# Four-stage hybrid block (chunked attention, MoE feed-forward, 16-head attention, MoE feed-forward) in raw Bass with hand-placed semaphores

A Trainium2 kernel in raw Bass, reviewed for correctness before it was run.

## The reference

~~~python
import numpy as np
import jax
import jax.numpy as jnp
def _softmax(x, axis=-1):
    return jax.nn.softmax(x, axis=axis)
def _gelu(x):
    return jax.nn.gelu(x, approximate=True)
def _silu(x):
    return jax.nn.silu(x)
def _sigmoid(x):
    return jax.nn.sigmoid(x)
def _layernorm(x, axis=-1, eps=1e-05):
    m = jnp.mean(x, axis=axis, keepdims=True)
    v = jnp.var(x, axis=axis, keepdims=True)
    return (x - m) / jnp.sqrt(v + eps)
def _scatter_add(tgt, idx, src, axis=0):
    return tgt.at[idx].add(src)
def _segment_sum(src, seg, n):
    return jax.ops.segment_sum(src, seg, n)
kernel_name = 'mk_hybrid_d1_jaxref_r8_991441'
def setup_inputs(seed: int=0):
    np.random.seed(seed)
    _w = jnp.asarray
    def _L0_attn_a_setup():
        import jax, jax.numpy as jnp
        import numpy as np
        B, S, E = (4, 512, 128)
        CHUNK = 32
        key = jax.random.key(seed)
        ks = jax.random.split(key, 9)
        sd = 1.0 / np.sqrt(E)
        x = jax.random.normal(ks[0], (B, S, E), dtype=jnp.float32)
        Wq = jax.random.normal(ks[1], (E, E), dtype=jnp.float32) * sd
        Wk = jax.random.normal(ks[2], (E, E), dtype=jnp.float32) * sd
        Wv = jax.random.normal(ks[3], (E, E), dtype=jnp.float32) * sd
        Wo = jax.random.normal(ks[4], (E, E), dtype=jnp.float32) * sd
        bq = jax.random.normal(ks[5], (E,), dtype=jnp.float32) * 0.01
        bk = jax.random.normal(ks[6], (E,), dtype=jnp.float32) * 0.01
        bv = jax.random.normal(ks[7], (E,), dtype=jnp.float32) * 0.01
        bo = jax.random.normal(ks[8], (E,), dtype=jnp.float32) * 0.01
        return {'x': x, 'Wq': Wq, 'bq': bq, 'Wk': Wk, 'bk': bk, 'Wv': Wv, 'bv': bv, 'Wo': Wo, 'bo': bo}
    _L0_attn_a_in = _L0_attn_a_setup()
    def _L0_attn_b_setup():
        import jax, jax.numpy as jnp
        import numpy as np
        EMBED_DIM = 128
        NUM_HEADS = 16
        HEAD_DIM = EMBED_DIM // NUM_HEADS
        BATCH = 2
        SEQ = 256
        key = jax.random.key(seed)
        k1, k2, k3, k4, k5 = jax.random.split(key, 5)
        scale_in = 1.0 / np.sqrt(EMBED_DIM)
        return {'x': jax.random.normal(k1, (BATCH, SEQ, EMBED_DIM), dtype=jnp.float32), 'head_mask': jnp.ones((NUM_HEADS,), dtype=jnp.float32), 'qkv_w': jax.random.normal(k2, (3 * EMBED_DIM, EMBED_DIM), dtype=jnp.float32) * scale_in, 'qkv_b': jax.random.normal(k3, (3 * EMBED_DIM,), dtype=jnp.float32) * 0.02, 'fc_w': jax.random.normal(k4, (EMBED_DIM, EMBED_DIM), dtype=jnp.float32) * scale_in, 'fc_b': jax.random.normal(k5, (EMBED_DIM,), dtype=jnp.float32) * 0.02}
    _L0_attn_b_in = _L0_attn_b_setup()
    def _L0_ffn_setup():
        import jax, jax.numpy as jnp
        import numpy as np
        B, L, D = (2, 128, 128)
        HID, E, K = (256, 8, 2)
        key = jax.random.key(seed)
        ks = jax.random.split(key, 4)
        std = 0.02
        return {'x': jax.random.normal(ks[0], (B, L, D), dtype=jnp.float32), 'router_scale': jnp.ones((D,), dtype=jnp.float32), 'router_w': jax.random.normal(ks[1], (D, E), dtype=jnp.float32) * std, 'gating_w': jax.random.normal(ks[2], (E, 2, HID, D), dtype=jnp.float32) * std, 'linear_w': jax.random.normal(ks[3], (E, HID, D), dtype=jnp.float32) * std, 'per_expert_scale': jnp.ones((E,), dtype=jnp.float32)}
    _L0_ffn_in = _L0_ffn_setup()
    _d = {'L0_attn_a_x': _L0_attn_a_in['x'], 'L0_attn_a_Wq': _L0_attn_a_in['Wq'], 'L0_attn_a_bq': _L0_attn_a_in['bq'], 'L0_attn_a_Wk': _L0_attn_a_in['Wk'], 'L0_attn_a_bk': _L0_attn_a_in['bk'], 'L0_attn_a_Wv': _L0_attn_a_in['Wv'], 'L0_attn_a_bv': _L0_attn_a_in['bv'], 'L0_attn_a_Wo': _L0_attn_a_in['Wo'], 'L0_attn_a_bo': _L0_attn_a_in['bo'], 'L0_attn_b_head_mask': _L0_attn_b_in['head_mask'], 'L0_attn_b_qkv_w': _L0_attn_b_in['qkv_w'], 'L0_attn_b_qkv_b': _L0_attn_b_in['qkv_b'], 'L0_attn_b_fc_w': _L0_attn_b_in['fc_w'], 'L0_attn_b_fc_b': _L0_attn_b_in['fc_b'], 'L0_ffn_router_scale': _L0_ffn_in['router_scale'], 'L0_ffn_router_w': _L0_ffn_in['router_w'], 'L0_ffn_gating_w': _L0_ffn_in['gating_w'], 'L0_ffn_linear_w': _L0_ffn_in['linear_w'], 'L0_ffn_per_expert_scale': _L0_ffn_in['per_expert_scale']}
    _x0 = _d['L0_attn_a_x']
    _d['L0_attn_a_x'] = jax.random.normal(jax.random.fold_in(jax.random.key(seed), 1), (8, 512, 128), dtype=_x0.dtype)
    del _x0
    return _d
def reference(L0_attn_a_x, L0_attn_a_Wq, L0_attn_a_bq, L0_attn_a_Wk, L0_attn_a_bk, L0_attn_a_Wv, L0_attn_a_bv, L0_attn_a_Wo, L0_attn_a_bo, L0_attn_b_head_mask, L0_attn_b_qkv_w, L0_attn_b_qkv_b, L0_attn_b_fc_w, L0_attn_b_fc_b, L0_ffn_router_scale, L0_ffn_router_w, L0_ffn_gating_w, L0_ffn_linear_w, L0_ffn_per_expert_scale):
    def _L0_attn_a_ref(x, Wq, bq, Wk, bk, Wv, bv, Wo, bo):
        import jax, jax.numpy as jnp
        import numpy as np
        B, S, E = (4, 512, 128)
        CHUNK = 32
        b, s, e = x.shape
        nc = s // CHUNK
        scale = 1.0 / jnp.sqrt(jnp.asarray(e, x.dtype))
        Q = (x @ Wq + bq).reshape(b, nc, CHUNK, e)
        K = (x @ Wk + bk).reshape(b, nc, CHUNK, e)
        V = (x @ Wv + bv).reshape(b, nc, CHUNK, e)
        local_scores = jnp.einsum('bnqe,bnke->bnqk', Q, K) * scale
        local = jnp.einsum('bnqk,bnke->bnqe', jax.nn.softmax(local_scores, axis=-1), V)
        cross_scores = jnp.einsum('bnqe,bmke->bnmqk', Q, K) * scale
        cross = jnp.einsum('bnmqk,bnke->bnqe', jax.nn.softmax(cross_scores, axis=-1), V)
        combined = (local + cross).reshape(b, s, e)
        return combined @ Wo + bo
    def _L0_attn_b_ref(x, head_mask, qkv_w, qkv_b, fc_w, fc_b):
        import jax, jax.numpy as jnp
        import numpy as np
        EMBED_DIM = 128
        NUM_HEADS = 16
        HEAD_DIM = EMBED_DIM // NUM_HEADS
        BATCH = 2
        SEQ = 256
        N, S, D = x.shape
        H, hd = (NUM_HEADS, HEAD_DIM)
        qkv = jnp.einsum('nsd,ed->nse', x, qkv_w) + qkv_b
        qkv = qkv.reshape(N, S, H, 3, hd).transpose(3, 0, 2, 1, 4)
        q, k, v = (qkv[0], qkv[1], qkv[2])
        hm = head_mask.reshape(1, H, 1, 1)
        q = q * hm
        k = k * hm
        v = v * hm
        energy = jnp.einsum('nhqd,nhkd->nhqk', q, k)
        attention = jax.nn.softmax(energy / jnp.sqrt(jnp.float32(hd)), axis=-1)
        out = jnp.einsum('nhqk,nhkd->nhqd', attention, v)
        out = out.transpose(0, 2, 1, 3).reshape(N, S, H * hd)
        out = jnp.einsum('nsd,ed->nse', out, fc_w) + fc_b
        return out
    def _L0_ffn_ref(x, router_scale, router_w, gating_w, linear_w, per_expert_scale):
        import jax, jax.numpy as jnp
        import numpy as np
        B, L, D = (2, 128, 128)
        HID, E, K = (256, 8, 2)
        d = x.shape[-1]
        var = jnp.mean(jnp.square(x), axis=-1, keepdims=True)
        r_in = x * jax.lax.rsqrt(var + 1e-06)
        r_in = r_in * jax.lax.rsqrt(jnp.array(d, dtype=r_in.dtype)) * router_scale
        logits = jnp.dot(r_in, router_w).astype(jnp.float32)
        probs = jax.nn.softmax(logits, axis=-1)
        _, top_k_idx = jax.lax.top_k(logits, K)
        indicator = jax.nn.one_hot(top_k_idx, probs.shape[-1], dtype=probs.dtype)
        gate_weights = indicator.sum(axis=-2) * probs
        renorm = jnp.sum(gate_weights, axis=-1, keepdims=True)
        renorm = jnp.where(renorm > 0.0, renorm, 1.0)
        weights = probs / renorm
        top_k_w = jnp.take_along_axis(weights, top_k_idx, axis=-1)
        combine = jnp.einsum('blke,blk->ble', indicator, top_k_w)
        combine = combine * per_expert_scale
        gate0 = jnp.einsum('bld,ehd->bleh', x, gating_w[:, 0])
        gate1 = jnp.einsum('bld,ehd->bleh', x, gating_w[:, 1])
        act = jax.nn.gelu(gate0) * gate1
        out = jnp.einsum('bleh,ehd,ble->bld', act, linear_w, combine)
        return out.astype(x.dtype)
    x = L0_attn_a_x
    x = x + _L0_attn_a_ref(_layernorm(x, axis=-1), L0_attn_a_Wq, L0_attn_a_bq, L0_attn_a_Wk, L0_attn_a_bk, L0_attn_a_Wv, L0_attn_a_bv, L0_attn_a_Wo, L0_attn_a_bo)
    x = x + _L0_ffn_ref(_layernorm(x, axis=-1), L0_ffn_router_scale, L0_ffn_router_w, L0_ffn_gating_w, L0_ffn_linear_w, L0_ffn_per_expert_scale)
    x = x + _L0_attn_b_ref(_layernorm(x, axis=-1), L0_attn_b_head_mask, L0_attn_b_qkv_w, L0_attn_b_qkv_b, L0_attn_b_fc_w, L0_attn_b_fc_b)
    x = x + _L0_ffn_ref(_layernorm(x, axis=-1), L0_ffn_router_scale, L0_ffn_router_w, L0_ffn_gating_w, L0_ffn_linear_w, L0_ffn_per_expert_scale)
    return x
_drawn_inputs = setup_inputs
def setup_inputs(seed=0):
    import zlib
    import numpy as np
    out = dict(_drawn_inputs(seed))
    spreads = {'L0_ffn_router_scale': (1.0, 0.6), 'L0_ffn_per_expert_scale': (1.0, 0.6)}
    factors = {'L0_attn_a_bq': 8.0,
     'L0_attn_a_bk': 8.0,
     'L0_attn_a_bo': 8.0,
     'L0_attn_b_qkv_b': 8.0,
     'L0_attn_b_fc_b': 8.0,
     'L0_ffn_router_w': 8.0,
     'L0_ffn_gating_w': 8.0,
     'L0_ffn_linear_w': 8.0}
    for name, (base, spread) in spreads.items():
        noise = np.random.default_rng([zlib.crc32(name.encode()), seed]).standard_normal(out[name].shape)
        drawn = base * np.exp(spread * noise) if base else spread * noise
        out[name] = jnp.asarray(drawn.astype(out[name].dtype))
    for name, factor in factors.items():
        out[name] = (out[name] * factor).astype(out[name].dtype)
    return out
~~~

## The kernel

A first version; none has passed the check yet.

The kernel keeps the residual for all eight batches in SBUF and runs chunked attention plus routing, the expert feed-forward, 16-head attention plus routing, and the feed-forward again. Each engine has its own program, and monotonic semaphores order the engines against each other. The expert products, the 16-head score products and the max-row placement run in float32r, with operands split into high and low parts to keep near-fp32 accuracy. Large buffers are shared between phases so that everything fits in SBUF.

~~~python
import concourse.bass as bass
from concourse import mybir
from concourse.alu_op_type import AluOpType as ALU
from contextlib import ExitStack
ACT = mybir.ActivationFunctionType
AX = mybir.AxisListType
F32 = mybir.dt.float32
F32R = mybir.dt.float32r
U32 = mybir.dt.uint32
P = 128
B = 8
T = 4
S = P * T
CHUNK = 32
NC = S // CHUNK
H, HD = 16, 8
G = 4
GH = H // G
NE, HID = 8, 256
UNITS = NE * HID // P
ONE = 24
SCALE_A = float(P) ** -0.5
SCALE_B = float(HD) ** -0.5
AHEAD = 2
ACTS = 4
EBUFS = 4
N_CONST = 18
LN_LINKS, ROUTE_LINKS = 1, 17
def build(nc, d, out, stages=4):
    with ExitStack() as ctx:
        def sb(name, shape, dt=F32):
            return ctx.enter_context(nc.sbuf_tensor(name, shape, dt))
        def sem(name):
            return ctx.enter_context(nc.semaphore(name))
        banks = ctx.enter_context(nc.psum_tensor("banks", [P, 8, S], F32))
        bank = [banks[:, n, :] for n in range(8)]
        KEY_BANKS = (2, 4)
        res = sb("res", [P, B * T, P])
        xh, xl = sb("xh", [P, B * S], F32R), sb("xl", [P, B * S], F32R)
        combt = sb("combt", [2 * NE, S], F32R)
        combc = sb("combc", [P, T, 2 * NE])
        comb16 = sb("comb16", [P, B * T, 2 * NE])
        wq, wk, wv, wo = (sb(n, [P, P]) for n in ("wq", "wk", "wv", "wo"))
        wqb, wkb, wvb, wfc = (sb(n, [P, P]) for n in ("wqb", "wkb", "wvb", "wfc"))
        cols = sb("cols", [P, 8])
        rows = sb("rows", [P, 5, P])
        rw, rws = sb("rw", [P, NE]), sb("rws", [P, NE])
        pes = sb("pes", [P, NE])
        ident = sb("ident", [P, P])
        identr = sb("identr", [P, P], F32R)
        own = sb("own", [P, T, NC])
        block_mask = sb("block_mask", [P, T, CHUNK])
        iota = sb("iota", [P, NE])
        placer = sb("placer", [P, 4, G, P], F32R)
        pickr = sb("pickr", [2 * NE, NE, P], F32R)
        wstage = sb("wstage", [P, 3 * UNITS * P])
        wh, wl = sb("wh", [P, 3 * UNITS * P], F32R), sb("wl", [P, 3 * UNITS * P], F32R)
        stat = sb("stat", [P, T, 6])
        mv = sb("mv", [P, T, 2])
        rstd = sb("rstd", [P, T])
        xn = sb("xn", [P, T, P])
        xt = sb("xt", [P, S])
        rs = sb("rs", [P, T])
        consts = sb("consts", [P, 3, T])
        lg, lgn, ex8, sel, sel2, comb = (sb(n, [P, T, NE]) for n in ("lg", "lgn", "ex8", "sel", "sel2", "comb"))
        top = sb("top", [P, T, NE])
        topi = sb("topi", [P, T, NE], U32)
        topf = sb("topf", [P, T, 2])
        tot, ren, low0, rec1 = (sb(n, [P, T]) for n in ("tot", "ren", "low0", "rec1"))
        combh = sb("combh", [P, T, NE], F32R)
        qt, kt = sb("qt", [P, S]), sb("kt", [P, S])
        v = sb("v", [P, T, P])
        nmax = sb("nmax", [P, T, NC])
        tsum = sb("tsum", [P, T, NC])
        wgt = sb("wgt", [P, T, NC])
        shifted = sb("shifted", [P, T, S])
        expd = sb("expd", [P, T, S])
        place = expd[:, :, :].rearrange("p a (g q) -> p a g q", g=G)
        pick = shifted[0:2 * NE, 0:2, :].rearrange("p a (e q) -> p (a e) q", q=P)
        attn = sb("attn", [P, T, CHUNK])
        abd = sb("abd", [P, T, P])
        tcol = sb("tcol", [P, S])
        ccol = sb("ccol", [P, S])
        qv, kv = qt, kt
        qh, ql = sb("qh", [P, S], F32R), sb("ql", [P, S], F32R)
        pair = sb("pair", [P, 2 * ACTS, S], F32R)
        qp, kp = pair[:, 0:G, :], pair[:, G:2 * G, :]
        qpm = sb("qpm", [P, 2, S], F32R)
        kh, kl = qpm[:, 0, :], qpm[:, 1, :]
        nm = sb("nm", [P, T, GH])
        mpad = sb("mpad", [P, T, GH, 32], F32R)
        va = wstage[:, 2 * UNITS * P:].rearrange("p (t h c) -> p t h c", t=T, h=H)
        eb = wstage[:, 0:2 * UNITS * P].rearrange("p (n s) -> p n s", s=2 * S)
        rden = sb("rden", [P, T, GH])
        on = abd
        ov = tcol
        gel, prod = expd[:, 0:2, :], expd[:, 2:4, :]
        act = shifted
        acth, actl = pair[:, 0:ACTS, :], pair[:, ACTS:2 * ACTS, :]
        ocol = ccol
        names = """x_loaded w_loaded ffw_loaded consts_ready passed mv_ready rstd_ready pool_link half_ready rs_ready rws_ready wh_ready wl_ready
            link normed xt_ps xt_ready bias_added
            q_ps qt_ready v_ready s_ps shift_done exp_done wgt_ready weighted attn_ready abd_ready abd_ps
            abdt_ready c_ps ct_ready o_ps res_a
            normed2 xt2_ps xt2_ready xr_ready logit_ps lgn_ready ex8_ready comb_ready comb_ps combt_ready
            combc_ready gates gel_done prod_done cb_ps act_done acth_done actl_done down ocol_ready ot_ps res_f
            bnormed bxt_ps bxt_ready bqkv_ps qv_ready qh_ready ql_ready va_ready kp_ps kp_ready qp_ps qp_ready
            sc_ps sc_max mpad_ready qpm_ps qpm_ready st_ps st_exp pv_done ov_ready on_ps on_ready ont_ps
            ont_ready fc_ps res_b stored zeroed""".split()
        m = {n: sem(n) for n in names}
        block = ctx.enter_context(nc.Block())
        def tile(i, t):
            return res[:, bass.ds(i * T + t, 1), :].rearrange("p a d -> p (a d)")
        def batch(i):
            return res[:, bass.ds(i * T, T), :]
        def over_tiles(ap2):
            return ap2.unsqueeze(1).to_broadcast([P, T, P])
        @block.sync
        def _(sp):
            x_rows = d["x"].rearrange("(b t p) e -> b p t e", t=T, p=P)
            sp.dma_start(batch(0), x_rows[0]).then_inc(m["x_loaded"], 16)
            with sp.Fori(1, B) as i:
                sp.wait_ge(m["x_loaded"], i * 16)
                sp.dma_start(batch(i), x_rows[bass.ds(i, 1)].rearrange("b p t e -> p (b t) e")).then_inc(m["x_loaded"], 16)
            o_rows = out.rearrange("(b t p) e -> b p t e", t=T, p=P)
            n_res = {1: "res_a", 2: "res_f", 3: "res_b", 4: "res_f"}[stages]
            with sp.Fori(0, B) as i:
                sp.wait_ge(m[n_res], i + 1 + (B if stages == 4 else 0))
                sp.dma_start(o_rows[bass.ds(i, 1)].rearrange("b p t e -> p (b t) e"), batch(i)).then_inc(m["stored"], 16)
            sp.wait_ge(m["stored"], 16 * B)
        @block.vector
        def _(dve):
            link_at = [0]
            def chain(i, per, base):
                k = [0]
                def link(ins, alone=False):
                    ins.then_inc(m["link"], 1)
                    k[0] += 1
                    dve.wait_ge(m["link"], i * per + base + k[0])
                    if alone:
                        dve.sem_inc(m["passed"], 1)
                return link, k
            def layer_norm(i, order, link, done):
                dve.sem_inc(m["passed"], 1)
                for t in range(T):
                    last = dve.bn_stats(stat[:, t, :], tile(i, t))
                link(last, alone=True)
                for t in range(T):
                    last = dve.bn_aggr(mv[:, t, :], stat[:, t, :])
                last.then_inc(m["mv_ready"], 1)
                dve.wait_ge(m["rstd_ready"], order + 1)
                for t in range(T):
                    last = dve.tensor_scalar(xn[:, t, :], tile(i, t), mv[:, t, 0:1], rstd[:, t:t + 1],
                                             ALU.subtract, ALU.mult)
                last.then_inc(m[done], 1)
            def route(i, n, link):
                layer_norm(i, 2 * n + 1, link, "normed2")
                dve.wait_ge(m["rs_ready"], n + 1)
                dve.wait_ge(m["logit_ps"], n + 1)
                link(dve.tensor_tensor(lg[:, :, :], bank[4][:, 0:T * NE].rearrange("p (t e) -> p t e", e=NE),
                                       rs[:, :].unsqueeze(2).to_broadcast([P, T, NE]), ALU.mult), alone=True)
                for t in range(T):
                    last = dve.max(top[:, t, :], lg[:, t, :])
                link(last)
                dve.tensor_tensor(lgn[:, :, :], lg[:, :, :], top[:, :, 0:1].to_broadcast([P, T, NE]),
                                  ALU.subtract).then_inc(m["lgn_ready"], 1)
                for t in range(T):
                    last = dve.max_index(topi[:, t, :], top[:, t, :], lg[:, t, :])
                link(last)
                link(dve.tensor_copy(topf[:, :, :], topi[:, :, 0:2]))
                iota_t = iota[:, :].unsqueeze(1).to_broadcast([P, T, NE])
                dve.tensor_tensor(sel[:, :, :], iota_t, topf[:, :, 0:1].to_broadcast([P, T, NE]), ALU.is_equal)
                link(dve.tensor_tensor(sel2[:, :, :], iota_t, topf[:, :, 1:2].to_broadcast([P, T, NE]), ALU.is_equal))
                link(dve.tensor_tensor(sel[:, :, :], sel[:, :, :], sel2[:, :, :], ALU.add))
                dve.wait_ge(m["ex8_ready"], n + 1)
                link(dve.tensor_reduce(tot[:, :], ex8[:, :, :], AX.X, ALU.add))
                link(dve.reciprocal(rec1[:, :], tot[:, :]))
                link(dve.tensor_tensor(comb[:, :, :], ex8[:, :, :], rec1[:, :].unsqueeze(2).to_broadcast([P, T, NE]), ALU.mult))
                link(dve.tensor_tensor(comb[:, :, :], comb[:, :, :], sel[:, :, :], ALU.mult))
                link(dve.tensor_reduce(ren[:, :], comb[:, :, :], AX.X, ALU.add))
                link(dve.tensor_scalar(low0[:, :], ren[:, :], 0.0, None, ALU.is_le))
                link(dve.tensor_tensor(ren[:, :], ren[:, :], low0[:, :], ALU.max))
                link(dve.reciprocal(rec1[:, :], ren[:, :]))
                link(dve.tensor_tensor(comb[:, :, :], comb[:, :, :], rec1[:, :].unsqueeze(2).to_broadcast([P, T, NE]), ALU.mult))
                link(dve.tensor_tensor(comb[:, :, :], comb[:, :, :], pes[:, :].unsqueeze(1).to_broadcast([P, T, NE]), ALU.mult))
                link(dve.tensor_copy(combh[:, :, :], comb[:, :, :]))
                dve.tensor_copy(comb16[:, bass.ds(i * T, T), 0:NE], combh[:, :, :])
                dve.tensor_tensor(comb16[:, bass.ds(i * T, T), NE:2 * NE], comb[:, :, :], combh[:, :, :], ALU.subtract).then_inc(m["comb_ready"], 1)
            dve.wait_ge(m["w_loaded"], 16 * N_CONST)
            dve.tensor_copy(identr[:, :], ident[:, :])
            dve.tensor_copy(placer[:, :, :, :], place[:, :, :, :])
            dve.tensor_copy(pickr[:, :, :], pick[:, :, :])
            dve.memset(mpad[:, :, :, :].rearrange("p t h c -> p (t h c)").bitcast(F32), 0.0).then_inc(m["consts_ready"], 1)
            dve.tensor_scalar(rws[:, :], rw[:, :], cols[:, 5:6], SCALE_A, ALU.mult, ALU.mult).then_inc(m["rws_ready"], 1)
            A_LINKS = 3 * T + LN_LINKS * 2 + ROUTE_LINKS
            with dve.Fori(0, B) as i:
                link, k = chain(i, A_LINKS, 0)
                dve.wait_ge(m["x_loaded"], i * 16 + 16)
                layer_norm(i, 2 * i, link, "normed")
                dve.wait_ge(m["q_ps"], i * 3 + 3)
                dve.tensor_tensor(v[:, :, :], bank[3][:, :].rearrange("p (t e) -> p t e", e=P), over_tiles(rows[:, 0, :]),
                                  ALU.add).then_inc(m["v_ready"], 1)
                def shift(t):
                    dve.wait_ge(m["s_ps"], i * T + t + 1)
                    scores = bank[4 + t][:, :].rearrange("p (m k) -> p m k", k=CHUNK)
                    link(dve.tensor_reduce(nmax[:, t, :], scores, AX.X, ALU.max, negate=True))
                    dve.tensor_tensor(shifted[:, t, :].rearrange("p (m k) -> p m k", k=CHUNK), scores,
                                      nmax[:, t, :].unsqueeze(2).to_broadcast([P, NC, CHUNK]), ALU.add).then_inc(m["shift_done"], 1)
                def weigh(t):
                    dve.wait_ge(m["exp_done"], i * T + t + 1)
                    link(dve.tensor_reduce(tsum[:, t, :], expd[:, t, :].rearrange("p (m k) -> p m k", k=CHUNK), AX.X, ALU.add))
                    link(dve.reciprocal(tsum[:, t, :], tsum[:, t, :]))
                    dve.tensor_tensor(wgt[:, t, :], tsum[:, t, :], own[:, t, :], ALU.mult).then_inc(m["wgt_ready"], 1)
                def collect(t):
                    dve.wait_ge(m["weighted"], i * T + t + 1)
                    dve.tensor_reduce(attn[:, t, :], shifted[:, t, :].rearrange("p (m k) -> p k m", k=CHUNK), AX.X,
                                      ALU.add).then_inc(m["attn_ready"], 1)
                for step, t in ((shift, 0), (shift, 1), (weigh, 0), (shift, 2), (weigh, 1), (collect, 0), (shift, 3),
                                (weigh, 2), (collect, 1), (weigh, 3), (collect, 2), (collect, 3)):
                    step(t)
                dve.wait_ge(m["o_ps"], i + 1)
                dve.wait_ge(m["bias_added"], i + 1)
                dve.tensor_tensor(batch(i), batch(i), bank[2][:, :].rearrange("p (t e) -> p t e", e=P),
                                  ALU.add).then_inc(m["res_a"], 1)
                dve.wait_ge(m["res_a"], i + 1)
                route(i, i, link)
                assert k[0] == A_LINKS, k[0]
            link_base = B * A_LINKS
            dve.wait_ge(m["wh_ready"], 1)
            dve.tensor_tensor(wl[:, :], wstage[:, :], wh[:, :], ALU.subtract).then_inc(m["wl_ready"], 1)
            dve.wait_ge(m["wl_ready"], 1)
            dve.memset(wstage[:, 2 * UNITS * P:], 0.0).then_inc(m["zeroed"], 1)
            dve.wait_ge(m["zeroed"], 1)
            dve.memset(va[:, :, :, HD:HD + 1], 1.0)
            def feed_forward(first):
                with dve.Fori(first, first + B) as n:
                    i = n - first
                    def gate(u):
                        dve.wait_ge(m["gel_done"], n * UNITS + u + 1)
                        if u % 2 == 0:
                            dve.wait_ge(m["cb_ps"], n * NE + u // 2 + 1)
                        dve.tensor_tensor(prod[:, u % 2, :], bank[2 + u % 2][:, :], gel[:, u % 2, :], ALU.mult).then_inc(m["prod_done"], 1)
                        dve.wait_ge(m["prod_done"], n * UNITS + u + 1)
                        if u >= ACTS:
                            dve.wait_ge(m["actl_done"], n * UNITS + u - ACTS + 1)
                        dve.tensor_tensor(act[:, u % ACTS, :], bank[4 + (u // 2) % 2][:, :], prod[:, u % 2, :], ALU.mult).then_inc(m["act_done"], 1)
                    for u in range(UNITS):
                        gate(u)
                    dve.wait_ge(m["ot_ps"], n + 1)
                    dve.tensor_tensor(batch(i), batch(i), bank[7][:, :].rearrange("p (t e) -> p t e", e=P),
                                      ALU.add).then_inc(m["res_f"], 1)
            if stages >= 2:
                feed_forward(0)
            if stages >= 3:
                B_LINKS = LN_LINKS * 2 + ROUTE_LINKS + 1 + 2 * G
                with dve.Fori(0, B) as i:
                    link, k = chain(i, B_LINKS, link_base)
                    layer_norm(i, 2 * (i + B), link, "bnormed")
                    dve.wait_ge(m["bqkv_ps"], i * 3 + 1)
                    dve.tensor_scalar(qv[:, :], bank[1][:, :], cols[:, 2:3], cols[:, 4:5], ALU.add, ALU.mult).then_inc(m["qv_ready"], 1)
                    dve.wait_ge(m["bqkv_ps"], i * 3 + 2)
                    dve.tensor_scalar(kv[:, :], bank[2][:, :], cols[:, 3:4], cols[:, 4:5], ALU.add, ALU.mult).then_inc(m["qv_ready"], 1)
                    dve.wait_ge(m["bqkv_ps"], i * 3 + 3)
                    link(dve.tensor_tensor(v[:, :, :], bank[3][:, :].rearrange("p (t e) -> p t e", e=P), over_tiles(rows[:, 2, :]), ALU.add))
                    vm = rows[:, 4, :].rearrange("p (h j) -> p h j", j=HD)
                    for t in range(T):
                        last = dve.tensor_tensor(va[:, t, :, 0:HD], v[:, t, :].rearrange("p (h j) -> p h j", j=HD), vm, ALU.mult)
                    last.then_inc(m["va_ready"], 1)
                    def normalise(g):
                        dve.wait_ge(m["on_ps"], i * G + g + 1)
                        sums = bank[7][:, :].rearrange("p (t h c) -> p t h c", h=GH, c=32)
                        link(dve.reciprocal(rden[:, :, :], sums[:, :, :, HD]))
                        for t in range(T):
                            last = dve.tensor_tensor(on[:, t, g * 32:g * 32 + 32].rearrange("p (h j) -> p h j", j=HD), sums[:, t, :, 0:HD],
                                                     rden[:, t, :].unsqueeze(2).to_broadcast([P, GH, HD]), ALU.mult)
                        last.then_inc(m["on_ready"], 1)
                    for g in range(G):
                        for t in range(T):
                            for hh in range(GH):
                                n = (g * T + t) * GH + hh
                                dve.wait_ge(m["sc_ps"], i * (H * T) + n + 1)
                                dve.tensor_reduce(nm[:, t, hh:hh + 1], bank[n % 2][:, :], AX.X, ALU.max, negate=True).then_inc(m["sc_max"], 1)
                            if t == 1 and g >= 2:
                                normalise(g - 2)
                        dve.wait_ge(m["sc_max"], i * (H * T) + (g + 1) * T * GH)
                        if g >= 1:
                            dve.wait_ge(m["qpm_ps"], i * G + g)
                        link(dve.tensor_copy(mpad[:, :, :, ONE], nm[:, :, :]))
                        dve.tensor_tensor(mpad[:, :, :, ONE + 1], nm[:, :, :], mpad[:, :, :, ONE], ALU.subtract).then_inc(m["mpad_ready"], 1)
                    normalise(G - 2)
                    normalise(G - 1)
                    dve.wait_ge(m["fc_ps"], i + 1)
                    dve.wait_ge(m["bias_added"], B + i + 1)
                    dve.tensor_tensor(batch(i), batch(i), bank[2][:, :].rearrange("p (t e) -> p t e", e=P),
                                      ALU.add).then_inc(m["res_b"], 1)
                    dve.wait_ge(m["res_b"], i + 1)
                    route(i, i + B, link)
                    assert k[0] == B_LINKS, k[0]
            if stages >= 4:
                feed_forward(B)
        @block.scalar
        def _(act_e):
            small = [(wq, "wq"), (wk, "wk"), (wv, "wv"), (wo, "wo"), (wqb, "wqb"), (wkb, "wkb"), (wvb, "wvb"), (wfc, "wfc"),
                     (cols, "cols"), (rw, "rw"), (ident, "ident")]
            for dst, name in small:
                act_e.dma_start(dst[:, :], d[name]).then_inc(m["w_loaded"], 16)
            act_e.dma_start(rows[:, :, :], d["rows"].unsqueeze(0).to_broadcast([P, 5, P])).then_inc(m["w_loaded"], 16)
            act_e.dma_start(pes[:, :], d["pes"].unsqueeze(0).to_broadcast([P, NE])).then_inc(m["w_loaded"], 16)
            act_e.dma_start(own[:, :, :], d["own"]).then_inc(m["w_loaded"], 16)
            act_e.dma_start(block_mask[:, :, :], d["block_mask"]).then_inc(m["w_loaded"], 16)
            act_e.dma_start(iota[:, :], d["iota"]).then_inc(m["w_loaded"], 16)
            act_e.dma_start(place[:, :, :, :], d["place"]).then_inc(m["w_loaded"], 16)
            act_e.dma_start(pick[:, :, :], d["pick"]).then_inc(m["w_loaded"], 16)
            act_e.dma_start(wstage[:, 0:2 * UNITS * P], d["wgate"]).then_inc(m["ffw_loaded"], 16)
            act_e.dma_start(wstage[:, 2 * UNITS * P:], d["wdown"]).then_inc(m["ffw_loaded"], 16)
            def copy(dst, src):
                return act_e.activation(dst, src, ACT.Copy)
            def route(i, n):
                act_e.wait_ge(m["xt2_ps"], n + 1)
                copy(xt[:, :], bank[3][:, :]).then_inc(m["xt2_ready"], 1)
                act_e.wait_ge(m["lgn_ready"], n + 1)
                act_e.activation(ex8[:, :, :], lgn[:, :, :], ACT.Exp).then_inc(m["ex8_ready"], 1)
                act_e.wait_ge(m["xr_ready"], 2 * n + 2)
            act_e.wait_ge(m["w_loaded"], 16 * N_CONST)
            with act_e.Fori(0, B) as i:
                act_e.wait_ge(m["xt_ps"], i + 1)
                copy(xt[:, :], bank[0][:, :]).then_inc(m["xt_ready"], 1)
                act_e.wait_ge(m["q_ps"], i * 3 + 1)
                act_e.activation(qt[:, :], bank[1][:, :], ACT.Identity, bias=cols[:, 0:1]).then_inc(m["qt_ready"], 1)
                act_e.wait_ge(m["q_ps"], i * 3 + 2)
                act_e.activation(kt[:, :], bank[2][:, :], ACT.Identity, bias=cols[:, 1:2]).then_inc(m["qt_ready"], 1)
                for t in range(T):
                    act_e.wait_ge(m["shift_done"], i * T + t + 1)
                    act_e.activation(expd[:, t, :], shifted[:, t, :], ACT.Exp, scale=SCALE_A).then_inc(m["exp_done"], 1)
                act_e.wait_ge(m["abd_ps"], i + 1)
                copy(tcol[:, :], bank[0][:, :]).then_inc(m["abdt_ready"], 1)
                act_e.wait_ge(m["c_ps"], i + 1)
                copy(ccol[:, :], bank[1][:, :]).then_inc(m["ct_ready"], 1)
                route(i, i)
            act_e.wait_ge(m["ffw_loaded"], 32)
            copy(wh[:, :], wstage[:, :]).then_inc(m["wh_ready"], 1)
            def feed_forward(first):
                with act_e.Fori(first, first + B) as n:
                    act_e.wait_ge(m["comb_ready"], n + 1)
                    copy(combc[:, :, :], comb16[:, bass.ds((n - first) * T, T), :]).then_inc(m["combc_ready"], 1)
                    act_e.wait_ge(m["comb_ps"], n + 1)
                    copy(combt[:, :], bank[7][0:2 * NE, :]).then_inc(m["combt_ready"], 1)
                    def high(u):
                        act_e.wait_ge(m["act_done"], n * UNITS + u + 1)
                        if u >= ACTS:
                            act_e.wait_ge(m["down"], n * UNITS + u - ACTS + 1)
                        copy(acth[:, u % ACTS, :], act[:, u % ACTS, :]).then_inc(m["acth_done"], 1)
                    for u in range(UNITS):
                        act_e.wait_ge(m["gates"], n * UNITS + u + 1)
                        if u >= 2:
                            act_e.wait_ge(m["prod_done"], n * UNITS + u - 1)
                        act_e.activation(gel[:, u % 2, :], bank[u % 2][:, :], ACT.Gelu_apprx_tanh).then_inc(m["gel_done"], 1)
                        if u >= 1:
                            high(u - 1)
                    high(UNITS - 1)
                    act_e.wait_ge(m["down"], n * UNITS + UNITS)
                    copy(ocol[:, :], bank[6][:, :]).then_inc(m["ocol_ready"], 1)
            if stages >= 2:
                feed_forward(0)
            if stages >= 3:
                with act_e.Fori(0, B) as i:
                    act_e.wait_ge(m["bxt_ps"], i + 1)
                    copy(xt[:, :], bank[0][:, :]).then_inc(m["bxt_ready"], 1)
                    act_e.wait_ge(m["qv_ready"], i * 2 + 1)
                    copy(qh[:, :], qv[:, :]).then_inc(m["qh_ready"], 1)
                    act_e.wait_ge(m["qv_ready"], i * 2 + 2)
                    copy(kh[:, :], kv[:, :]).then_inc(m["qh_ready"], 1)
                    for g in range(G):
                        act_e.wait_ge(m["qp_ps"], i * 2 * G + 2 * g + 1)
                        copy(qp[:, g, :], bank[4 + (2 * g) % 4][:, :]).then_inc(m["qp_ready"], 1)
                        act_e.wait_ge(m["qp_ps"], i * 2 * G + 2 * g + 2)
                        act_e.activation(kp[:, g, :], bank[4 + (2 * g + 1) % 4][:, :], ACT.Identity, bias=cols[:, 6:7]).then_inc(m["qp_ready"], 1)
                    for g in range(G):
                        act_e.wait_ge(m["qpm_ps"], i * G + g + 1)
                        copy(qpm[:, g % 2, :], bank[7][:, :]).then_inc(m["qpm_ready"], 1)
                        for t in range(T):
                            for pair in range(2):
                                n = (g * T + t) * 2 + pair
                                act_e.wait_ge(m["st_ps"], i * (H * T // 2) + n + 1)
                                if n >= EBUFS:
                                    act_e.wait_ge(m["pv_done"], i * (G * T) + (n - EBUFS) // 2 + 1)
                                two = KEY_BANKS[n % 2]
                                act_e.activation(eb[:, n % EBUFS, :], banks[:, two:two + 2, :].rearrange("p a s -> p (a s)"),
                                                 ACT.Exp, scale=SCALE_B).then_inc(m["st_exp"], 1)
                        act_e.wait_ge(m["pv_done"], i * (G * T) + (g + 1) * T)
                        copy(ov[:, :], bank[6][:, :]).then_inc(m["ov_ready"], 1)
                    act_e.wait_ge(m["ont_ps"], i + 1)
                    copy(ccol[:, :], bank[0][:, :]).then_inc(m["ont_ready"], 1)
                    route(i, i + B)
            if stages >= 4:
                feed_forward(B)
        @block.gpsimd
        def _(pool):
            for n, value in enumerate((-0.5, 1e-5, 1e-6)):
                pool.memset(consts[:, n, :], value).then_inc(m["half_ready"], 1)
            pool.wait_ge(m["w_loaded"], 16 * N_CONST)
            pool.wait_ge(m["half_ready"], 3)
            def step(out, in0, in1, op, count):
                pool.tensor_tensor(out, in0, in1, op).then_inc(m["pool_link"], 1)
                pool.wait_ge(m["pool_link"], count)
            POOL_STEPS = 5
            def deviation(order, count):
                pool.wait_ge(m["mv_ready"], order + 1)
                step(rstd[:, :], mv[:, :, 1], consts[:, 1, :], ALU.add, count)
                pool.tensor_tensor(rstd[:, :], rstd[:, :], consts[:, 0, :], ALU.pow).then_inc(m["rstd_ready"], 1)
            def route(i, n):
                at = n * POOL_STEPS + 1
                deviation(2 * n + 1, at + 1)
                pool.wait_ge(m["rstd_ready"], 2 * n + 2)
                step(rs[:, :], rstd[:, :], rstd[:, :], ALU.mult, at + 2)
                step(rs[:, :], rs[:, :], mv[:, :, 1], ALU.mult, at + 3)
                step(rs[:, :], rs[:, :], consts[:, 2, :], ALU.add, at + 4)
                pool.tensor_tensor(rs[:, :], rs[:, :], consts[:, 0, :], ALU.pow).then_inc(m["rs_ready"], 1)
                pool.wait_ge(m["xt2_ready"], n + 1)
                pool.tensor_copy(xh[:, bass.ds(i * S, S)], xt[:, :]).then_inc(m["xr_ready"], 1)
                pool.wait_ge(m["xr_ready"], 2 * n + 1)
                pool.tensor_tensor(xl[:, bass.ds(i * S, S)], xt[:, :], xh[:, bass.ds(i * S, S)], ALU.subtract).then_inc(m["xr_ready"], 1)
            with pool.Fori(0, B) as i:
                deviation(2 * i, i * POOL_STEPS + 1)
                pool.wait_ge(m["normed"], i + 1)
                pool.tensor_tensor(batch(i), batch(i), over_tiles(rows[:, 1, :]), ALU.add).then_inc(m["bias_added"], 1)
                for t in range(T):
                    pool.wait_ge(m["wgt_ready"], i * T + t + 1)
                    pool.tensor_tensor(shifted[:, t, :].rearrange("p (m k) -> p m k", k=CHUNK),
                                       expd[:, t, :].rearrange("p (m k) -> p m k", k=CHUNK),
                                       wgt[:, t, :].unsqueeze(2).to_broadcast([P, NC, CHUNK]), ALU.mult).then_inc(m["weighted"], 1)
                    if t >= 1:
                        pool.wait_ge(m["attn_ready"], i * T + t)
                        pool.tensor_tensor(abd[:, t - 1, :].rearrange("p (c k) -> p c k", k=CHUNK), block_mask[:, :, :],
                                           attn[:, t - 1, :].unsqueeze(1).to_broadcast([P, T, CHUNK]), ALU.mult).then_inc(m["abd_ready"], 1)
                pool.wait_ge(m["attn_ready"], i * T + T)
                pool.tensor_tensor(abd[:, T - 1, :].rearrange("p (c k) -> p c k", k=CHUNK), block_mask[:, :, :],
                                   attn[:, T - 1, :].unsqueeze(1).to_broadcast([P, T, CHUNK]), ALU.mult).then_inc(m["abd_ready"], 1)
                route(i, i)
            def feed_forward(first):
                with pool.Fori(first, first + B) as n:
                    for u in range(UNITS):
                        pool.wait_ge(m["acth_done"], n * UNITS + u + 1)
                        pool.tensor_tensor(actl[:, u % ACTS, :], act[:, u % ACTS, :], acth[:, u % ACTS, :],
                                           ALU.subtract).then_inc(m["actl_done"], 1)
            if stages >= 2:
                feed_forward(0)
            if stages >= 3:
                with pool.Fori(0, B) as i:
                    deviation(2 * (i + B), (i + B) * POOL_STEPS + 1)
                    pool.wait_ge(m["bnormed"], i + 1)
                    pool.tensor_tensor(batch(i), batch(i), over_tiles(rows[:, 3, :]), ALU.add).then_inc(m["bias_added"], 1)
                    pool.wait_ge(m["qh_ready"], i * 2 + 1)
                    pool.tensor_tensor(ql[:, :], qv[:, :], qh[:, :], ALU.subtract).then_inc(m["ql_ready"], 1)
                    pool.wait_ge(m["qh_ready"], i * 2 + 2)
                    pool.tensor_tensor(kl[:, :], kv[:, :], kh[:, :], ALU.subtract).then_inc(m["ql_ready"], 1)
                    route(i, i + B)
            if stages >= 4:
                feed_forward(B)
        @block.tensor
        def _(pe):
            pe.wait_ge(m["w_loaded"], 16 * N_CONST)
            pe.wait_ge(m["consts_ready"], 1)
            pe.wait_ge(m["rws_ready"], 1)
            def transposes(to, src, rows_out=P):
                for t in range(T):
                    last = pe.transpose(to[0:rows_out, t * P:(t + 1) * P], src[:, t, :], ident[:, :])
                return last
            def by_tile(to, columns, w):
                for t in range(T):
                    last = pe.matmul(to[:, t * P:(t + 1) * P], columns[:, t * P:(t + 1) * P], w, start=True, stop=True)
                return last
            def route(i, n):
                pe.wait_ge(m["normed2"], n + 1)
                transposes(bank[3], xn).then_inc(m["xt2_ps"], 1)
                pe.wait_ge(m["xt2_ready"], n + 1)
                for t in range(T):
                    last = pe.matmul(bank[4][:, t * NE:(t + 1) * NE], xt[:, t * P:(t + 1) * P], rws[:, :], start=True, stop=True)
                last.then_inc(m["logit_ps"], 1)
            with pe.Fori(0, B) as i:
                pe.wait_ge(m["normed"], i + 1)
                transposes(bank[0], xn).then_inc(m["xt_ps"], 1)
                pe.wait_ge(m["xt_ready"], i + 1)
                pe.matmul(bank[1][:, :], wq[:, :], xt[:, :], start=True, stop=True).then_inc(m["q_ps"], 1)
                pe.matmul(bank[2][:, :], wk[:, :], xt[:, :], start=True, stop=True).then_inc(m["q_ps"], 1)
                by_tile(bank[3], xt, wv[:, :]).then_inc(m["q_ps"], 1)
                pe.wait_ge(m["qt_ready"], i * 2 + 2)
                for t in range(T):
                    pe.matmul(bank[4 + t][:, :], qt[:, t * P:(t + 1) * P], kt[:, :], start=True, stop=True).then_inc(m["s_ps"], 1)
                for t in range(T):
                    pe.wait_ge(m["abd_ready"], i * T + t + 1)
                    last = pe.transpose(bank[0][:, t * P:(t + 1) * P], abd[:, t, :], ident[:, :])
                last.then_inc(m["abd_ps"], 1)
                pe.wait_ge(m["abdt_ready"], i + 1)
                pe.wait_ge(m["v_ready"], i + 1)
                for t in range(T):
                    last = pe.matmul(bank[1][:, t * P:(t + 1) * P], v[:, t, :], tcol[:, t * P:(t + 1) * P], start=True, stop=True)
                last.then_inc(m["c_ps"], 1)
                pe.wait_ge(m["ct_ready"], i + 1)
                by_tile(bank[2], ccol, wo[:, :]).then_inc(m["o_ps"], 1)
                route(i, i)
            def feed_forward(first):
                pe.wait_ge(m["xr_ready"], 2 * (first + B))
                pe.wait_ge(m["comb_ready"], first + B)
                pe.wait_ge(m["wl_ready"], 1)
                with pe.Fori(first, first + B) as n:
                    i = n - first
                    high, low = xh[:, bass.ds(i * S, S)], xl[:, bass.ds(i * S, S)]
                    pe.wait_ge(m["combc_ready"], n + 1)
                    transposes(bank[7], combc, 2 * NE).then_inc(m["comb_ps"], 1)
                    def three(to, w0, high, low, start, stop):
                        pe.matmul(to, wh[:, w0:w0 + P], high, start=start, stop=False)
                        pe.matmul(to, wh[:, w0:w0 + P], low, start=False, stop=False)
                        return pe.matmul(to, wl[:, w0:w0 + P], high, start=False, stop=stop)
                    def down(u):
                        pe.wait_ge(m["actl_done"], n * UNITS + u + 1)
                        last = three(bank[6][:, :], (2 * UNITS + u) * P, acth[:, u % ACTS, :], actl[:, u % ACTS, :],
                                     u == 0, u == UNITS - 1)
                        last.then_inc(m["down"], 1)
                        return last
                    for u in range(UNITS):
                        if u >= 2:
                            pe.wait_ge(m["prod_done"], n * UNITS + u - 1)
                        three(bank[u % 2][:, :], u * P, high, low, True, True)
                        three(bank[2 + u % 2][:, :], (UNITS + u) * P, high, low, True, True).then_inc(m["gates"], 1)
                        if u % 2 == 0:
                            if u >= 4:
                                pe.wait_ge(m["act_done"], n * UNITS + u - 2)
                            if u == 0:
                                pe.wait_ge(m["combt_ready"], n + 1)
                            pe.matmul(bank[4 + (u // 2) % 2][:, :], pickr[:, u // 2, :], combt[:, :],
                                      start=True, stop=True).then_inc(m["cb_ps"], 1)
                        if u >= AHEAD:
                            down(u - AHEAD)
                    for u in range(UNITS - AHEAD, UNITS):
                        last = down(u)
                    pe.wait_ge(m["ocol_ready"], n + 1)
                    for t in range(T):
                        last = pe.transpose(bank[7][:, t * P:(t + 1) * P], ocol[:, t * P:(t + 1) * P], ident[:, :])
                    last.then_inc(m["ot_ps"], 1)
                    pe.wait_ge(m["res_f"], n + 1)
            if stages >= 2:
                feed_forward(0)
            if stages >= 3:
                with pe.Fori(0, B) as i:
                    pe.wait_ge(m["bnormed"], i + 1)
                    transposes(bank[0], xn).then_inc(m["bxt_ps"], 1)
                    pe.wait_ge(m["bxt_ready"], i + 1)
                    pe.matmul(bank[1][:, :], wqb[:, :], xt[:, :], start=True, stop=True).then_inc(m["bqkv_ps"], 1)
                    pe.matmul(bank[2][:, :], wkb[:, :], xt[:, :], start=True, stop=True).then_inc(m["bqkv_ps"], 1)
                    by_tile(bank[3], xt, wvb[:, :]).then_inc(m["bqkv_ps"], 1)
                    pe.wait_ge(m["ql_ready"], i * 2 + 2)
                    for g in range(G):
                        for part, (hi, lo) in enumerate(((qh, ql), (kh, kl))):
                            n = 2 * g + part
                            to = bank[4 + n % 4]
                            if n >= 4:
                                pe.wait_ge(m["qp_ready"], i * 2 * G + n - 3)
                            pe.matmul(to[:, :], placer[:, 2 * part, g, :], hi[:, :], start=True, stop=False)
                            pe.matmul(to[:, :], placer[:, 2 * part + 1, g, :], lo[:, :], start=False, stop=True).then_inc(m["qp_ps"], 1)
                    pe.wait_ge(m["qp_ready"], i * 2 * G + 2 * G)
                    pe.wait_ge(m["va_ready"], i + 1)
                    def scores(g, t):
                        for hh in range(GH):
                            n = (g * T + t) * GH + hh
                            if n >= 2:
                                pe.wait_ge(m["sc_max"], i * (H * T) + n - 1)
                            r = 32 * hh
                            pe.matmul(bank[n % 2][:, :], qp[r:r + 32, g, t * P:(t + 1) * P], kp[r:r + 32, g, :],
                                      start=True, stop=True, tile_position=(r, 0)).then_inc(m["sc_ps"], 1)
                    def max_rows(g):
                        pe.wait_ge(m["mpad_ready"], i * G + g + 1)
                        if g >= 2:
                            pe.wait_ge(m["on_ready"], i * G + g - 1)
                        pe.matmul(bank[7][:, :], placer[:, 0, g, :], qh[:, :], start=True, stop=False)
                        pe.matmul(bank[7][:, :], placer[:, 1, g, :], ql[:, :], start=False, stop=False)
                        for t in range(T):
                            last = pe.matmul(bank[7][:, t * P:(t + 1) * P], mpad[:, t, :, :].rearrange("p h c -> p (h c)"), identr[:, :],
                                             start=False, stop=t == T - 1)
                        last.then_inc(m["qpm_ps"], 1)
                    def keys(g, t):
                        for hh in range(GH):
                            n = (g * T + t) * 2 + hh // 2
                            if n >= 2 and hh % 2 == 0:
                                pe.wait_ge(m["st_exp"], i * (H * T // 2) + n - 1)
                            r = 32 * hh
                            last = pe.matmul(bank[KEY_BANKS[n % 2] + hh % 2][:, :], kp[r:r + 32, g, t * P:(t + 1) * P], qpm[r:r + 32, g % 2, :],
                                             start=True, stop=True, tile_position=(r, 0))
                            if hh % 2:
                                last.then_inc(m["st_ps"], 1)
                    def values(g, t):
                        pe.wait_ge(m["st_exp"], i * (H * T // 2) + (g * T + t + 1) * 2)
                        if t == 0 and g >= 1:
                            pe.wait_ge(m["ov_ready"], i * G + g)
                        for hh in range(GH):
                            n = (g * T + t) * 2 + hh // 2
                            last = pe.matmul(bank[6][32 * hh:32 * hh + 32, :], va[:, t, g * GH + hh, :],
                                             eb[:, n % EBUFS, (hh % 2) * S:(hh % 2 + 1) * S], start=t == 0, stop=t == T - 1,
                                             tile_position=(0, 32 * hh))
                        last.then_inc(m["pv_done"], 1)
                    def to_rows(g):
                        pe.wait_ge(m["ov_ready"], i * G + g + 1)
                        if g == G - 1:
                            pe.wait_ge(m["on_ready"], i * G + g)
                        for t in range(T):
                            last = pe.transpose(bank[7][:, t * P:(t + 1) * P], ov[:, t * P:(t + 1) * P], ident[:, :])
                        last.then_inc(m["on_ps"], 1)
                    for t in range(T):
                        scores(0, t)
                    max_rows(0)
                    for g in range(G):
                        pe.wait_ge(m["qpm_ready"], i * G + g + 1)
                        for t in range(T):
                            keys(g, t)
                            if t >= 1:
                                values(g, t - 1)
                            if t == 0 and g >= 1:
                                to_rows(g - 1)
                            if g + 1 < G:
                                scores(g + 1, t)
                        values(g, T - 1)
                        if g + 1 < G:
                            max_rows(g + 1)
                    to_rows(G - 1)
                    pe.wait_ge(m["on_ready"], i * G + G)
                    transposes(bank[0], on).then_inc(m["ont_ps"], 1)
                    pe.wait_ge(m["ont_ready"], i + 1)
                    by_tile(bank[2], ccol, wfc[:, :]).then_inc(m["fc_ps"], 1)
                    route(i, i + B)
            if stages >= 4:
                feed_forward(B)
_INS = ("x", "wq", "wk", "wv", "wo", "wqb", "wkb", "wvb", "wfc", "cols", "rows", "rw", "pes", "wgate", "wdown",
        "ident", "own", "block_mask", "iota", "place", "pick")
def kernel(L0_attn_a_x, L0_attn_a_Wq, L0_attn_a_bq, L0_attn_a_Wk, L0_attn_a_bk, L0_attn_a_Wv, L0_attn_a_bv, L0_attn_a_Wo,
           L0_attn_a_bo, L0_attn_b_head_mask, L0_attn_b_qkv_w, L0_attn_b_qkv_b, L0_attn_b_fc_w, L0_attn_b_fc_b,
           L0_ffn_router_scale, L0_ffn_router_w, L0_ffn_gating_w, L0_ffn_linear_w, L0_ffn_per_expert_scale, stages=4):
    import numpy as np
    import concourse.bacc as bacc
    from concourse.bass_utils import run_bass_kernel_spmd
    A = np.asarray
    qkv = A(L0_attn_b_qkv_w).reshape(H, 3, HD, P)
    qkvb = A(L0_attn_b_qkv_b).reshape(H, 3, HD)
    mask = np.repeat(A(L0_attn_b_head_mask), HD)
    p = np.arange(P)
    own = np.where(np.arange(NC)[None, None, :] == np.arange(T)[None, :, None] * T + p[:, None, None] // CHUNK, 2, 1)
    block_mask = np.broadcast_to(np.arange(T)[None, :, None] == p[:, None, None] // CHUNK, (P, T, CHUNK))
    one_rows = (p % 32 == ONE) | (p % 32 == ONE + 1)
    place = np.zeros((P, 4, G, P), np.float32)
    for part, copies in enumerate(((0, 1), (2,), (0, 2), (1,))):
        for c in copies:
            for h in range(H):
                for j in range(HD):
                    place[h * HD + j, part, h // GH, h % GH * 32 + c * HD + j] = 1
    pick = (np.arange(2 * NE)[:, None, None] % NE == np.arange(NE)[None, :, None]) * np.ones((1, 1, P))
    arrays = {
        "x": A(L0_attn_a_x).reshape(B * S, P), "wq": A(L0_attn_a_Wq), "wk": A(L0_attn_a_Wk), "wv": A(L0_attn_a_Wv), "wo": A(L0_attn_a_Wo),
        "wqb": qkv[:, 0].reshape(P, P).T, "wkb": qkv[:, 1].reshape(P, P).T, "wvb": qkv[:, 2].reshape(P, P).T,
        "wfc": A(L0_attn_b_fc_w).T,
        "cols": np.stack([A(L0_attn_a_bq), A(L0_attn_a_bk), qkvb[:, 0].reshape(P), qkvb[:, 1].reshape(P), mask,
                          A(L0_ffn_router_scale), one_rows.astype(np.float32), np.zeros(P, np.float32)], 1),
        "rows": np.stack([A(L0_attn_a_bv), A(L0_attn_a_bo), qkvb[:, 2].reshape(P), A(L0_attn_b_fc_b), mask]),
        "rw": A(L0_ffn_router_w), "pes": A(L0_ffn_per_expert_scale),
        "wgate": A(L0_ffn_gating_w).transpose(3, 1, 0, 2).reshape(P, 2 * UNITS * P),
        "wdown": A(L0_ffn_linear_w).reshape(UNITS, P, P).transpose(1, 0, 2).reshape(P, UNITS * P),
        "ident": np.eye(P, dtype=np.float32), "own": own.astype(np.float32), "block_mask": block_mask.astype(np.float32),
        "iota": np.broadcast_to(np.arange(NE, dtype=np.float32), (P, NE)), "place": place, "pick": pick.astype(np.float32),
    }
    nc = bacc.Bacc("TRN2", target_bir_lowering=False, num_devices=1)
    sent, d = {}, {}
    for name in _INS:
        a = np.ascontiguousarray(arrays[name])
        sent[f"in_{name}"] = a
        d[name] = nc.dram_tensor(f"in_{name}", a.shape, mybir.dt.from_np(a.dtype), kind="ExternalInput").ap()
    out = nc.dram_tensor("out", (B * S, P), F32, kind="ExternalOutput").ap()
    build(nc, d, out, stages)
    r = run_bass_kernel_spmd(nc, [sent], core_ids=[0])
    return r.results[0]["out"].reshape(B, S, P)
~~~

## The check

The check is the build for the chip, then a run in the instruction-level simulator with its race detector on. The run must end, and the outputs must be finite and agree with the reference within bounds. The ways it can end:

A. it passes
B. a data race: two accesses to the same memory (SBUF, PSUM or DRAM) that nothing orders, a PSUM bank conflict among them
C. a semaphore race: a wait that different increments can meet, or an increment or clear that is not ordered with a wait and can change what the wait sees
D. deadlock or hang: instructions wait on each other for ever, whether the build finds the cycle, the simulator stops, or the run times out
E. NaN or inf turns up in an output or on the way
F. wrong values: finite, but they differ from the reference by more than the check allows
G. a read of memory that was never written or still holds another tile's data, or an access out of bounds
H. the build refuses the kernel: no space, an operand or instruction that the hardware rules do not allow, or a check of the builder such as low-precision accumulation
I. the chip stops the program with an error

## The review, before the run

**Space.** The `sb` tensors add up to about 210,400 bytes per partition. The Trainium skill's SBUF page leaves about 208 KiB (212,992 bytes) after the descriptor scratch, so they fit with little to spare. The 85 semaphores are within the 256 on the core, of which some are reserved.

**Link counts.** Stage A has 1 (layer norm) + 4 (`shift`) + 8 (`weigh`) + 1 + 17 (`route`) = 31 = `A_LINKS`. Stage B has 1 + 1 (`v`) + 4 (`mpad`) + 4 (`normalise`) + 1 + 17 = 28 = `B_LINKS`. `link_base` is 248. Pool makes 5 `pool_link` steps per trip, matching `POOL_STEPS`.

**DMA semaphores.** `w_loaded` gets 18 × 16 and is waited on only at the total. The `x_loaded` transfers are serialised by `sp.wait_ge(m["x_loaded"], i * 16)`. Safe.

**Stage A.**
- `shifted[:, t]` goes DVE, ACT, Pool, DVE through `shift_done`, `exp_done`/`wgt_ready` and `weighted`.
- `xt` is protected by ACT's `wait_ge(m["xr_ready"], 2 * n + 2)`.
- Bank 3 is reused for the second transpose only after `v_ready`.
- Bank 4 logits are read before the next `normed`.
- The Pool bias add to `batch(i)` lies between `normed` and `bias_added`.
- The interleaved `shift`/`weigh`/`collect` order never waits on a later step.

**Feed-forward.**
- Gate banks: `prod_done >= n*16+u-1` means unit u-2 has been read by both ACT and DVE.
- Combine banks: `act_done >= n*16+u-2` covers units u-4 and u-3.
- `act[u%4]` waits for `actl_done` of u-4, and `acth` waits for `down` of u-4. `actl` follows through `acth_done`.
- Slots 0–3 of the next trip are covered by `down` = 16, `ot_ps` and `res_f`.
- PE runs two units ahead. `down(u-2)` needs only `high(u-2)`, which ACT issues after `gel(u-1)`, so there is no cycle.

**Stage B, bank 7.** This bank deserves a full trace. `max_rows(g)` writes it and ACT copies it (`qpm_ready`). Then `to_rows(g-1)` writes it and DVE reads it in `normalise`. `max_rows(g)` for g ≥ 2 waits for `on_ready` i*4+g-1, which is `normalise(g-2)`. `to_rows(3)` waits for `on_ready` i*4+3. DVE runs `normalise(g-2)` after t = 1 of group g, and the matching `to_rows` was issued before those scores. No cycle and no overlap.

**Stage B, other buffers.**
- Key banks wait for `st_exp` n-1.
- `eb[n%4]` waits for `pv_done` of (n-4)//2.
- `values` restarts bank 6 only after `ov_ready`.
- `kh`/`kl` share `qpm`, but ACT overwrites them only after `qpm_ps`, which follows the placement matmuls.
- `nm` is rewritten only after scores that PE issues behind `qpm_ready`, hence behind `mpad_ready`.
- The loop variable `pair` shadows only a local; `qp`, `kp` and `acth` are already bound.

**PSUM flags.** The four `values` column tiles start in separate quadrants. The skill's PSUM page gives a zero region as bank × written quadrants, so they do not clear each other. `max_rows` starts once over the whole bank and then accumulates. Row-tiled scores and keys never put two row tiles in one bank at the same time.

**Initialisation.** `va` is zeroed, waited on through `zeroed`, then given its ones column. `mpad` is fully cleared. `wstage` is reused only after `wh_ready` and `wl_ready`.

**Maths.** `own` doubles the local chunk, and V is taken from the query's chunk, as in the reference. `place` yields qh·kh + qh·kl + ql·kh. Rows 24–25 carry minus the row maximum. Router scale, top-2, renormalisation and tanh gelu all match. A near-tie in the top 2 could flip, but at about 1e-6 error that is unlikely.

**Least trusted place.** `mpad[...].bitcast(F32)` is memset as fp32 and later feeds float32r matmuls. A builder that insists on rounded float32r producers could object. Float32r outputs on Pool and `ALU.pow` there rest on the same trust.

A 0.60, B 0.09, C 0.03, D 0.05, E 0.02, F 0.08, G 0.02, H 0.10, I 0.01

Forecast: A

## The result

The version passed the check.

## Why

The build accepted the kernel, the run ended, the race detector raised nothing, and the values agreed. No earlier try and no run with a part left out is shown. The slips below are therefore deductions from the code, not run.

**Bank 7 in the 16-head stage.** Row placement and transposed outputs share it. `to_rows(g-1)` is issued behind `pe.wait_ge(m["qpm_ready"], i * G + g + 1)`, so ACT has finished copying the placement. `max_rows(g)` waits for `mpad_ready`. DVE issues that increment after `normalise(g - 2)` for g >= 2, so this wait already covers the read that `on_ready` names.

The last transposes have no such second cover. DVE runs `normalise(G - 2)` after its group loop. Only `if g == G - 1: pe.wait_ge(m["on_ready"], i * G + g)` keeps `to_rows(3)` off the bank while it is read. One less in that number would admit the write during `normalise(2)`.

**Banks 2 to 4 at the end of a 16-head trip.** They serve keys, then the output projection and `route`. `values(3, 3)` waits for `st_exp` to reach i*32 + 32, so every exponential of the trip has read its key banks.

**Gate banks in the feed-forward.** Unit u reuses the banks of u-2. `pe.wait_ge(m["prod_done"], n * UNITS + u - 1)` means units 0 to u-2 of the trip have been multiplied. With `u - 2` there, PE could write while DVE reads. The `down` calls do not replace this wait: before gates(u), PE has issued `down` only up to u-3.

**Feed-forward trip boundary.** `combc_ready` comes from ACT and says nothing about DVE's read of bank 7. `pe.wait_ge(m["res_f"], n + 1)` alone holds back the next trip's transposes into that bank.

**The four activation slots.** gates(u) follows `down(u-3)` on PE, and `down(u-3)` waits for `actl_done`. The readers of slot u-4 are therefore finished even apart from the `actl_done` wait in `gate`.

**Counters across stages.** `link_base = B * A_LINKS` is 248. With 0 there, every stage B `link` wait would be met at once, and DVE could read results still in flight. The assertions check `k[0]`, not the base. `bias_added` needs `B + i + 1` for the same reason: stage A has already left 8.

**Shared memory.** `eb` and `va` lie in `wstage`. DVE waits for `wl_ready` before the memset. ACT's first `eb` write follows PE work that waited for `wl_ready`. `kh` and `kl` lie in `qpm`, and ACT overwrites them after `qpm_ps`, behind the placement matmuls on PE.

**Numbers.** The placer gives qh·kh + qh·kl + ql·kh. Rows 24 and 25 of `qpm` carry the negated maximum in two parts against ones in `kp`. Those rows are zero in `qp`, so the scores are unaffected. `own` doubles the local chunk, and V comes from the query's chunk.

**Not settled.** The size of the errors and the smallest top-2 gap are not shown. The purpose of `passed`, on which no line waits, does not show in the code. The pass shows that the float32r memset through `bitcast(F32)` and Pool's float32r outputs are accepted here, not why.

## On a chip

The Trainium skill's page "ScalarE: Activation LUTs" gives measured `exp` errors of up to 165 ULP on trn2; whether the simulator reproduces the table results is not shown. A near-tie in the top-2 routing could therefore choose differently on a chip. No chip run is shown, so timing and bank collisions there are also open.

## The review in hindsight

The forecast was right. Its fullest step was the trace of bank 7 through `max_rows`, `to_rows` and `normalise`, including the last group's separate wait. The link counts (31, 28 and base 248), the 85 semaphores and the SBUF total also hold when recounted.

There are three real gaps. The review credits the `on_ready` wait in `max_rows` without noticing that `mpad_ready` already implies it, so it did not separate the sole guards from the doubled ones. It does not say what frees key banks 2 to 4 for the projection and `route`; the `st_exp` wait in `values` closes that. The "about 1e-6 error" behind the top-2 judgement is asserted, not worked out.

The float32r memset and the Pool outputs were fairly named as least trusted, since nothing shown decided them before the build.

## What to carry to other kernels

When one PSUM bank serves several purposes, list its uses in issue order and find, for each handover, the wait that implies the last reader has finished. Mark which waits are the only guard: the last group and the trip boundary can lack the cover that the steady state has. For counters that run on through several stages, check the base as well as the count per trip, because a base that is too small lets later waits pass before the increments they are meant for.
